# A change to a kernel

A Trainium2 kernel in Tile for eight cores. Each change is traced through the code before it is run; then its result is given, and at the end why.

## The inputs

From the reference program:

~~~python
kernel_name = 'mk_prb_d1_jaxref_r8_5c19c8'
~~~

The reference program's inputs, by name, type and shape, before any split over the cores:

~~~text
L0_attn_x: bfloat16 [2, 1024, 256]
L0_attn_Wq: bfloat16 [16, 256, 16]
L0_attn_bq: bfloat16 [16, 16]
L0_attn_Wk: bfloat16 [16, 256, 16]
L0_attn_bk: bfloat16 [16, 16]
L0_attn_Wv: bfloat16 [16, 256, 16]
L0_attn_bv: bfloat16 [16, 16]
L0_attn_Wo: bfloat16 [256, 256]
L0_attn_bo: bfloat16 [256]
L0_ffn_Wr: bfloat16 [256, 8]
L0_ffn_Wg: bfloat16 [8, 256, 256]
L0_ffn_Wu: bfloat16 [8, 256, 256]
L0_ffn_Wd: bfloat16 [8, 256, 256]
~~~

## The kernel

This version passes the check below.

~~~python
import concourse.bass as bass
import concourse.tile as tile
from concourse import mybir
from concourse.libnrt import PhysicalAddress, get_dma_mask_from_physical, logical_to_physical_core_id
F32, BF16, U32 = mybir.dt.float32, mybir.dt.bfloat16, mybir.dt.uint32
AF, ALU, AX = mybir.ActivationFunctionType, mybir.AluOpType, mybir.AxisListType
POOL = mybir.EngineType.Pool
ORDERED = {POOL, mybir.EngineType.PE, mybir.EngineType.Activation, mybir.EngineType.DVE, mybir.EngineType.SP}
SHIFT = 26.0
EPS = 1e-5
def input_shard_spec():
    grp = ("core_b", "hbm")
    return {
        "L0_attn_x": ("core_a", grp, None),
        "L0_attn_Wq": (grp, None, None),
        "L0_attn_bq": (grp, None),
        "L0_attn_Wk": (grp, None, None),
        "L0_attn_bk": (grp, None),
        "L0_attn_Wv": (grp, None, None),
        "L0_attn_bv": (grp, None),
    }
def bcast(ap, pos, n):
    a = list(ap.ap)
    a.insert(pos, [0, n])
    return bass.AP(tensor=ap.tensor, offset=ap.offset, ap=a)
def peers(arm):
    base = arm.logical - arm.logical % 8
    out = []
    for r in range(8):
        phys = logical_to_physical_core_id(base + r, arm.node_id_4, trn_type="TRN2")
        out.append((PhysicalAddress.from_phys(phys, node_id=arm.node_id_4), phys))
    return arm.logical % 8, out
def split_engines(mask, taken, n):
    mine = [e for e in range(16) if (mask & ~taken) >> e & 1][:n]
    assert len(mine) == n
    return sum(1 << e for e in mine)
def kernel(tc: tile.TileContext, ins: dict, outs: list) -> None:
    nc = tc.nc
    out = outs[0]
    x = ins["L0_attn_x"]
    with (
        tc.tile_pool(name="const", bufs=1) as cp,
        tc.tile_pool(name="work", bufs=2) as wp,
        tc.tile_pool(name="pt", bufs=4) as ptp,
        tc.tile_pool(name="ps_s", bufs=2, space=bass.MemoryType.PSUM) as ps_s,
        tc.tile_pool(name="ps_a", bufs=1, space=bass.MemoryType.PSUM) as ps_a,
        tc.tile_pool(name="ps_m", bufs=2, space=bass.MemoryType.PSUM) as ps_m,
        tc.tile_pool(name="ps_o", bufs=1, space=bass.MemoryType.PSUM) as ps_o,
    ):
        xT = [cp.tile([128, 4, 2, 128], BF16, name=f"xT{c}") for c in range(2)]
        y_rx = [cp.tile([128, 256], BF16, name=f"y_rx{c}") for c in range(2)]
        out_rx = cp.tile([128, 8, 2, 256], BF16, name="out_rx")
        nc.gpsimd.memset(out_rx[:, 0:4].bitcast(U32), 0)
        nc.vector.memset(out_rx[:, 4:8].bitcast(U32), 0)
        with (
            tc.collective(
                replica_groups=[list(range(8))],
                shared_outs=[xT[0][:], xT[1][:], y_rx[0][:], y_rx[1][:], out_rx[:]],
                sems=6,
            ) as cc,
            tc.manual_schedule(engines=ORDERED),
        ):
            body(tc, nc, cc, ins, out, cp, wp, ptp, ps_s, ps_a, ps_m, ps_o, xT, y_rx, out_rx)
def body(tc, nc, cc, ins, out, cp, wp, ptp, ps_s, ps_a, ps_m, ps_o, xT, y_rx, out_rx):
    s_x, s_y, s_o = cc.sems[0:2], cc.sems[2:4], cc.sems[4:6]
    x_sb = cp.tile([128, 2, 256], BF16, name="x_sb")
    nc.sync.dma_start(out=x_sb[:, 0, :], in_=ins["L0_attn_x"][0, 0:128, :])
    nc.scalar.dma_start(out=x_sb[:, 1, :], in_=ins["L0_attn_x"][0, 128:256, :])
    scr = cp.tile([128, 2], F32, name="scr")
    nc.vector.memset(scr[:], 1.0)
    nc.scalar.activation(out=scr[:, 0:1], in_=scr[:, 1:2], func=AF.Sqrt)
    wq = cp.tile([128, 2, 4, 32], BF16, name="wq")
    wk = cp.tile([128, 2, 4, 32], BF16, name="wk")
    wv = cp.tile([128, 2, 4, 16], BF16, name="wv")
    brow = cp.tile([1, 2, 4, 32], BF16, name="brow")
    ident = cp.tile([128, 128], BF16, name="ident")
    ones = cp.tile([128, 128], BF16, name="ones")
    qz = [cp.tile([128, 4, 512], BF16, name=f"qz{c}") for c in range(2)]
    nc.gpsimd.memset(wk[:].bitcast(U32), 0)
    nc.gpsimd.memset(wq[:].bitcast(U32), 0)
    nc.vector.memset(ones[:], 1.0)
    nc.gpsimd.affine_select(out=ident[:], in_=ones[:], pattern=[[1, 128]], compare_op=ALU.is_equal, fill=0.0, base=0, channel_multiplier=-1)
    nc.vector.memset(brow[:].bitcast(U32), 0)
    for c in range(2):
        nc.gpsimd.memset(qz[c][:].bitcast(U32), 0)
    vaug = cp.tile([128, 8, 4, 17], BF16, name="vaug")
    nc.vector.memset(vaug[:, :, :, 16:17], 1.0)
    iota8 = cp.tile([128, 8], F32, name="iota8")
    for e in range(8):
        nc.vector.memset(iota8[:, e:e + 1], float(e))
    nshift = cp.tile([128, 1], F32, name="nshift")
    nc.vector.memset(nshift[:], -SHIFT)
    wg, wu, wd = [], [], []
    wo = cp.tile([128, 2, 256], BF16, name="wo")
    bo = cp.tile([128, 256], BF16, name="bo")
    bv = cp.tile([128, 64], BF16, name="bv")
    wr = cp.tile([128, 2, 8], BF16, name="wr")
    def load_pair(lst, nm, e, gate=None):
        w = cp.tile([128, 4, 256], BF16, name=f"{nm}{e}")
        if gate is not None:
            nc.vector.tensor_copy(w[0:1, 0, 0:1], gate)
        nc.sync.dma_start(out=w[:], in_=ins[f"L0_ffn_{nm}"][e:e + 2, :, :].rearrange("e (k p) n -> p (e k) n", p=128))
        lst.extend([w[:, 0:2, :], w[:, 2:4, :]])
    load_pair(wg, "Wg", 0)
    load_pair(wu, "Wu", 0)
    for k in range(2):
        nc.scalar.dma_start(out=wq[:, k, :, 0:16], in_=ins["L0_attn_Wq"][:, k * 128:(k + 1) * 128, :].rearrange("h p d -> p h d"))
    nc.sync.dma_start(out=wr[:], in_=ins["L0_ffn_Wr"][:, :].rearrange("(k p) e -> p k e", p=128))
    for k in range(2):
        nc.sync.dma_start(out=wk[:, k, :, 0:16], in_=ins["L0_attn_Wk"][:, k * 128:(k + 1) * 128, :].rearrange("h p d -> p h d"))
    nc.sync.dma_start(out=brow[:, 0, :, 0:16], in_=ins["L0_attn_bq"][:, :].rearrange("(one h) d -> one h d", one=1))
    nc.sync.dma_start(out=brow[:, 1, :, 0:16], in_=ins["L0_attn_bk"][:, :].rearrange("(one h) d -> one h d", one=1))
    for k in range(2):
        nc.sync.dma_start(out=wv[:, k, :, :], in_=ins["L0_attn_Wv"][:, k * 128:(k + 1) * 128, :].rearrange("h p d -> p h d"))
    nc.sync.dma_start(out=bv[:], in_=bcast(ins["L0_attn_bv"][:, :].rearrange("h d -> (h d)"), 0, 128))
    stats = cp.tile([128, 2, 6], F32, name="stats")
    mv = cp.tile([128, 2, 2], F32, name="mv")
    rstd = cp.tile([128, 2], F32, name="rstd")
    nmean = cp.tile([128, 2], F32, name="nmean")
    xn = cp.tile([128, 2, 256], BF16, name="xn")
    xmine = cp.tile([128, 2, 2, 128], BF16, name="xmine")
    xr = cp.tile([128, 2, 2, 128], BF16, name="xr")
    def send_x(c):
        for arm in tc.SwitchCoreId([POOL], n=256):
            r, pa = peers(arm)
            me = pa[r][1]
            tr, taken = [], 0
            for g in range(4):
                to, phys = pa[r - r % 4 + g]
                m = split_engines(get_dma_mask_from_physical(me, phys), taken, 4)
                taken |= m
                tr.append(bass.RemoteDMATransfer(dma_engine_mask=m, srcs=[xmine[:, c]], dsts=[bass.Dst(xT[c][:, r % 4, :, :], rid=to.rid, pnc=to.pnc, write_sem=s_x[c].sem)]))
            cc.remote_dma_fused(tr)
    def norm_stats(t):
        nc.vector.bn_stats(stats[:, t, :], x_sb[:, t, :])
        nc.vector.bn_aggr(mv[:, t, :], stats[:, t, :])
        nc.vector.tensor_scalar(out=rstd[:, t:t + 1], in0=mv[:, t, 1:2], scalar1=EPS, scalar2=None, op0=ALU.add)
        nc.scalar.activation(out=rstd[:, t:t + 1], in_=rstd[:, t:t + 1], func=AF.Sqrt)
    def norm_apply(t):
        nc.vector.reciprocal(rstd[:, t:t + 1], rstd[:, t:t + 1])
        nc.vector.tensor_scalar(out=xn[:, t, :], in0=x_sb[:, t, :], scalar1=mv[:, t, 0:1], scalar2=rstd[:, t:t + 1], op0=ALU.subtract, op1=ALU.mult)
    def turn(dst, src, t, copy):
        p = ps_m.tile([128, 2, 128], BF16, tag="m")
        for k in range(2):
            nc.tensor.transpose(p[:, k, :], src[:, t, k * 128:(k + 1) * 128], ident[:])
        copy(dst[:, t], p[:])
    norm_stats(0)
    norm_stats(1)
    norm_apply(0)
    norm_apply(1)
    turn(xmine, xn, 0, nc.vector.tensor_copy)
    send_x(0)
    turn(xmine, xn, 1, nc.vector.tensor_copy)
    send_x(1)
    nc.vector.tensor_scalar(out=nmean[:], in0=mv[:, :, 0], scalar1=-1.0, scalar2=None, op0=ALU.mult)
    nc.scalar.activation(out=scr[:, 0:1], in_=scr[:, 1:2], func=AF.Exp)
    for t in range(2):
        turn(xr, x_sb, t, nc.scalar.copy)
    pl = ps_m.tile([128, 3, 8], F32, tag="m")
    for c in range(2):
        for k in range(2):
            nc.tensor.matmul(pl[:, c, :], lhsT=xr[:, c, k, :], rhs=wr[:, k, :], start=(k == 0), stop=(k == 1))
    for k in range(2):
        nc.tensor.matmul(pl[:, 2, :], lhsT=ones[:], rhs=wr[:, k, :], start=(k == 0), stop=(k == 1))
    pb = ps_o.tile([128, 2], F32, tag="mo")
    for j in range(2):
        nc.tensor.matmul(pb[:, j:j + 1], lhsT=brow[:, j, :, :], rhs=ones[0:1, 0:1], start=True, stop=True)
    cs = cp.tile([128, 8], F32, name="cs")
    nc.vector.tensor_copy(cs[:], pl[:, 2, :])
    bqf = cp.tile([128, 2], F32, name="bqf")
    nc.vector.tensor_copy(bqf[:], pb[:])
    lg = cp.tile([128, 2, 8], F32, name="lg")
    for c in range(2):
        nc.vector.scalar_tensor_tensor(out=lg[:, c, :], in0=cs[:], scalar=nmean[:, c:c + 1], in1=pl[:, c, :], op0=ALU.mult, op1=ALU.add)
    for c in range(2):
        nc.vector.tensor_scalar(out=lg[:, c, :], in0=lg[:, c, :], scalar1=rstd[:, c:c + 1], scalar2=None, op0=ALU.mult)
    top = cp.tile([128, 2, 8], F32, name="top")
    idx = cp.tile([128, 2, 8], U32, name="idx")
    for c in range(2):
        nc.vector.max_with_indices(out_max=top[:, c, :], out_indices=idx[:, c, :], in_=lg[:, c, :])
    idf = cp.tile([128, 2, 2], F32, name="idf")
    wt = cp.tile([128, 2, 2], F32, name="wt")
    nc.vector.tensor_tensor(out=wt[:, :, 1], in0=top[:, :, 1], in1=top[:, :, 0], op=ALU.subtract)
    nc.scalar.activation(out=wt[:, :, 1], in_=wt[:, :, 1], func=AF.Exp)
    nc.vector.tensor_copy(idf[:], idx[:, :, 0:2])
    den = cp.tile([128, 2], F32, name="den")
    nc.vector.tensor_scalar(out=den[:], in0=wt[:, :, 1], scalar1=1.0, scalar2=2.0, op0=ALU.add, op1=ALU.mult)
    nc.vector.reciprocal(wt[:, :, 0], den[:])
    nc.vector.tensor_tensor(out=wt[:, :, 1], in0=wt[:, :, 1], in1=wt[:, :, 0], op=ALU.mult)
    we = cp.tile([128, 2, 8], F32, name="we")
    we2 = cp.tile([128, 2, 8], F32, name="we2")
    web = cp.tile([128, 2, 8], BF16, name="web")
    for c in range(2):
        nc.vector.tensor_scalar(out=we[:, c, :], in0=iota8[:], scalar1=idf[:, c, 0:1], scalar2=wt[:, c, 0:1], op0=ALU.is_equal, op1=ALU.mult)
        nc.vector.tensor_scalar(out=we2[:, c, :], in0=iota8[:], scalar1=idf[:, c, 1:2], scalar2=wt[:, c, 1:2], op0=ALU.is_equal, op1=ALU.mult)
    nc.vector.tensor_tensor(out=web[:], in0=we[:], in1=we2[:], op=ALU.add)
    wb = cp.tile([128, 8, 256], BF16, name="wb")
    def make_wb(q):
        pw = ps_m.tile([128, 2, 256], F32, tag="m")
        for j in range(2):
            for c in range(2):
                nc.tensor.matmul(pw[:, j, c * 128:(c + 1) * 128], lhsT=web[:, c, 2 * q + j:2 * q + j + 1].to_broadcast([128, 128]), rhs=ident[:], start=True, stop=True)
        nc.scalar.copy(wb[:, 2 * q:2 * q + 2, :], pw[:])
    kT = cp.tile([128, 4, 2, 128], BF16, name="kT")
    qT = [cp.tile([128, 512], BF16, name=f"qT{c}") for c in range(2)]
    def do_k(c):
        p = ps_m.tile([128, 512], F32, tag="m")
        for k in range(2):
            nc.tensor.matmul(p[:], lhsT=wk[:, k, :, :], rhs=xT[c][:, :, k, :], start=(k == 0), stop=(k == 1))
        nc.scalar.activation(out=kT[:, :, c, :], in_=p[:].rearrange("p (g t) -> p g t", g=4), func=AF.Identity, bias=bqf[:, 1:2])
    def do_q(c):
        p = ps_m.tile([128, 512], F32, tag="m")
        for k in range(2):
            nc.tensor.matmul(p[:], lhsT=wq[:, k, :, :], rhs=xT[c][:, :, k, :], start=(k == 0), stop=(k == 1))
        nc.vector.tensor_scalar(out=qT[c][:], in0=p[:], scalar1=bqf[:, 0:1], scalar2=None, op0=ALU.add)
    def spread_q(c, hs):
        for h in hs:
            nc.vector.tensor_copy(qz[c][32 * h:32 * h + 32, h, :], qT[c][32 * h:32 * h + 32, :])
    def do_v(c):
        p = ps_m.tile([128, 4, 64], F32, tag="m")
        for g in range(4):
            for k in range(2):
                nc.tensor.matmul(p[:, g, :], lhsT=xT[c][:, g, k, :], rhs=wv[:, k, :, :], start=(k == 0), stop=(k == 1))
        nc.vector.tensor_tensor(out=vaug[:].rearrange("p (g c) h e -> p g c h e", c=2)[:, :, c, :, 0:16], in0=p[:].rearrange("p g (h d) -> p g h d", h=4), in1=bcast(bv[:].rearrange("p (h d) -> p h d", h=4), 1, 4), op=ALU.add)
    mo = ps_o.tile([128, 2, 256], F32, tag="mo")
    state = {"first": True}
    def acc_mo(c, lhsT, rhs):
        nc.tensor.matmul(mo[:, c, :], lhsT=lhsT, rhs=rhs, start=state["first"], stop=True, skip_group_check=True)
        state["first"] = False
    def moe_up(e, m):
        p = ps_m.tile([128, 2, 256], F32, tag="m")
        for k in range(2):
            nc.tensor.matmul(p[:, 0, :], lhsT=wg[e][:, k, m * 128:(m + 1) * 128], rhs=xmine[:, :, k, :], start=(k == 0), stop=(k == 1))
        for k in range(2):
            nc.tensor.matmul(p[:, 1, :], lhsT=wu[e][:, k, m * 128:(m + 1) * 128], rhs=xmine[:, :, k, :], start=(k == 0), stop=(k == 1))
        th = wp.tile([128, 256], BF16, tag="th")
        nc.scalar.activation(out=th[:], in_=p[:, 0, :], func=AF.Tanh, scale=0.5)
        h = wp.tile([128, 256], F32, tag="h")
        nc.vector.scalar_tensor_tensor(out=h[:], in0=th[:], scalar=1.0, in1=p[:, 0, :], op0=ALU.add, op1=ALU.mult)
        a = wp.tile([128, 256], BF16, tag="a")
        nc.vector.scalar_tensor_tensor(out=a[:], in0=h[:], scalar=14.0, in1=p[:, 1, :], op0=ALU.min, op1=ALU.mult)
        aw = wp.tile([128, 256], BF16, tag="aw", bufs=4)
        nc.gpsimd.tensor_tensor(out=aw[:], in0=a[:], in1=wb[:, e, :], op=ALU.mult)
        return aw
    def moe_down(e, m, a):
        for c in range(2):
            acc_mo(c, a[:, c * 128:(c + 1) * 128], wd[e][:, m, :])
    accs = {}
    def scores(c, kb, h0, hs, i0):
        n = 4 - i0
        st = 512 if hs == 2 else n * 128
        s = ps_s.tile([128, hs, st], F32, tag="s")
        for hh in range(hs):
            nc.tensor.matmul(s[:, hh, 0:n * 128], lhsT=kT[:, kb // 2, kb % 2, :], rhs=qz[c][:, h0 + hh, i0 * 128:512], start=True, stop=True)
        p = ptp.tile([128, hs, n * 128], BF16, tag="p")
        nc.scalar.activation(out=p[:], in_=s[:, :, 0:n * 128], func=AF.Exp, bias=nshift[:], scale=0.25)
        if 2 * i0 + c == kb:
            nc.gpsimd.affine_select(out=p[:, :, 0:128], in_=p[:, :, 0:128], pattern=[[0, hs], [1, 128]], compare_op=ALU.is_ge, fill=0.0, base=0, channel_multiplier=-1)
        return p
    def pv(c, kb, h0, hs, i0, p):
        first = c not in accs
        if first:
            accs[c] = ps_a.tile([128, 4, 68], F32, tag="acc", name=f"acc{c}")
        for hh in range(hs):
            h = h0 + hh
            for i in range(4 - i0):
                nc.tensor.matmul(accs[c][:, i0 + i, h * 17:(h + 1) * 17], lhsT=p[:, hh, i * 128:(i + 1) * 128], rhs=vaug[:, kb, h, :], start=first, stop=True, skip_group_check=True)
                first = False
    def send_y(c):
        a4 = accs[c][:].rearrange("p i (h e) -> p (i h) e", e=17)
        rec = wp.tile([128, 16], F32, tag="rec")
        nc.vector.reciprocal(rec[:], a4[:, :, 16])
        y = wp.tile([128, 4, 64], BF16, tag="y")
        nc.vector.tensor_tensor(out=y[:].rearrange("p i (h d) -> p (i h) d", d=16), in0=a4[:, :, 0:16], in1=bcast(rec[:], 2, 16), op=ALU.mult)
        for arm in tc.SwitchCoreId([POOL], n=256):
            r, pa = peers(arm)
            me = pa[r][1]
            g = r % 4
            tr, taken = [], 0
            for i in range(4):
                to, phys = pa[r - g + i]
                m = split_engines(get_dma_mask_from_physical(me, phys), taken, 4)
                taken |= m
                tr.append(bass.RemoteDMATransfer(dma_engine_mask=m, srcs=[y[:, i, :]], dsts=[bass.Dst(y_rx[c][:, 64 * g:64 * g + 64], rid=to.rid, pnc=to.pnc, write_sem=s_y[c].sem)]))
            cc.remote_dma_fused(tr)
    ov = out.rearrange("b (g c p) d -> p (b g) c d", g=4, c=2)
    out_sb = cp.tile([128, 2, 256], BF16, name="out_sb")
    xbo = cp.tile([128, 2, 256], F32, name="xbo")
    def project(c):
        cc.wait_inc(s_y[c], 16, acquire=[y_rx[c][:]])
        p = ps_m.tile([128, 2, 128], BF16, tag="m")
        for k in range(2):
            nc.tensor.transpose(p[:, k, :], y_rx[c][:, k * 128:(k + 1) * 128], ident[:])
        yT = wp.tile([128, 2, 128], BF16, tag="yT")
        nc.vector.tensor_copy(yT[:], p[:])
        for k in range(2):
            acc_mo(c, yT[:, k, :], wo[:, k, :])
    def finish(c):
        nc.vector.tensor_tensor(out=out_sb[:, c, :], in0=mo[:, c, :], in1=xbo[:, c, :], op=ALU.add)
        for arm in tc.SwitchCoreId([POOL], n=256):
            r, pa = peers(arm)
            me = pa[r][1]
            to, phys = pa[0]
            m = split_engines(get_dma_mask_from_physical(me, phys), 0, 8)
            cc.remote_dma_fused([bass.RemoteDMATransfer(dma_engine_mask=m, srcs=[out_sb[:, c, :]], dsts=[bass.Dst(out_rx[:, r, c, :], rid=to.rid, pnc=to.pnc, write_sem=s_o[c].sem)])])
            if r == 0:
                cc.wait_inc(s_o[c], 64, acquire=[out_rx[:]])
        nc.sync.dma_start(out=ov[:, :, c, :], in_=out_rx[:, :, c, :])
    steps = []
    for c in range(2):
        for kb in range(7 + c):
            i0 = max(0, (kb - c + 1) // 2)
            hs = 2 if i0 < 2 else 4
            for h0 in range(0, 4, hs):
                steps.append((c, kb, h0, hs, i0))
    last_e = max(i for i, st in enumerate(steps) if st[0] == 0)
    todo = [(e, m) for e in range(8) for m in range(2)]
    pend = []
    def moe_next(lag=2):
        if todo:
            e, m = todo.pop(0)
            pend.append((e, m, moe_up(e, m)))
        if pend and (len(pend) > lag or not todo):
            moe_down(*pend.pop(0))
    make_wb(0)
    moe_next(9)
    moe_next(9)
    for c in range(2):
        cc.wait_inc(s_x[c], 16, acquire=[xT[c][:]])
        if c == 0:
            do_q(0)
            do_k(0)
            spread_q(0, range(4))
            load_pair(wd, "Wd", 0, gate=xT[0][0:1, 0, 0, 0:1])
            live = [scores(*steps[0])]
            live.append(scores(*steps[1]))
            for e in range(2, 8, 2):
                load_pair(wg, "Wg", e)
                load_pair(wu, "Wu", e)
                load_pair(wd, "Wd", e)
                if e == 4:
                    nc.sync.dma_start(out=bo[:], in_=bcast(ins["L0_attn_bo"][:], 0, 128))
            nc.sync.dma_start(out=wo[:], in_=ins["L0_attn_Wo"][:, :].rearrange("(k p) n -> p k n", p=128))
            make_wb(1)
            do_v(0)
    do_k(1)
    do_v(1)
    n = len(steps)
    n_pieces = len(todo)
    span = n - 3
    for i, st in enumerate(steps):
        if (i + 1) * n_pieces // span > i * n_pieces // span:
            moe_next()
        pv(*st, live[i])
        if i == last_e:
            send_y(0)
        if i + 2 < n:
            live.append(scores(*steps[i + 2]))
        if i in (1, 2):
            make_wb(i + 1)
        if i == 4:
            do_q(1)
        if i in (5, 6):
            spread_q(1, (2 * i - 10, 2 * i - 9))
        if i == last_e - 2:
            nc.gpsimd.tensor_tensor(out=xbo[:], in0=x_sb[:], in1=bcast(bo[:], 1, 2), op=ALU.add)
        if i == last_e + 5:
            project(0)
    while pend:
        moe_next()
    send_y(1)
    finish(0)
    project(1)
    finish(1)
~~~

## The check

Each version is built for the chip and then run in the instruction-level simulator with its race detector on. The run must end, and the outputs must be finite and agree with the reference within bounds. A version can fail by a data race, a semaphore race, a deadlock, NaN or inf, wrong values, a read of memory that it has not written, or a refusal by the build. The simulator fills memory that was never written with NaN and refuses most reads of bytes that still belong to an earlier tile. Tile gives a tile its slot at its first write; tiles of one tag take their slots in the order in which the code first writes them, while other ready work may be reordered; a deadlock over slots is found when the kernel is built.

## Change 1, to the kernel above

~~~diff
--- before.py
+++ after.py
@@ -76,8 +76,8 @@
     ident = cp.tile([128, 128], BF16, name="ident")
     ones = cp.tile([128, 128], BF16, name="ones")
     qz = [cp.tile([128, 4, 512], BF16, name=f"qz{c}") for c in range(2)]
+    nc.gpsimd.memset(wq[:].bitcast(U32), 0)
     nc.gpsimd.memset(wk[:].bitcast(U32), 0)
-    nc.gpsimd.memset(wq[:].bitcast(U32), 0)
     nc.vector.memset(ones[:], 1.0)
     nc.gpsimd.affine_select(out=ident[:], in_=ones[:], pattern=[[1, 128]], compare_op=ALU.is_equal, fill=0.0, base=0, channel_multiplier=-1)
     nc.vector.memset(brow[:].bitcast(U32), 0)
@@ -90,6 +90,8 @@
         nc.vector.memset(iota8[:, e:e + 1], float(e))
     nshift = cp.tile([128, 1], F32, name="nshift")
     nc.vector.memset(nshift[:], -SHIFT)
+    eps = cp.tile([128, 1], F32, name="eps")
+    nc.vector.memset(eps[:], EPS)
     wg, wu, wd = [], [], []
     wo = cp.tile([128, 2, 256], BF16, name="wo")
     bo = cp.tile([128, 256], BF16, name="bo")
@@ -103,9 +105,9 @@
         lst.extend([w[:, 0:2, :], w[:, 2:4, :]])
     load_pair(wg, "Wg", 0)
     load_pair(wu, "Wu", 0)
+    nc.scalar.dma_start(out=wr[:], in_=ins["L0_ffn_Wr"][:, :].rearrange("(k p) e -> p k e", p=128))
     for k in range(2):
         nc.scalar.dma_start(out=wq[:, k, :, 0:16], in_=ins["L0_attn_Wq"][:, k * 128:(k + 1) * 128, :].rearrange("h p d -> p h d"))
-    nc.sync.dma_start(out=wr[:], in_=ins["L0_ffn_Wr"][:, :].rearrange("(k p) e -> p k e", p=128))
     for k in range(2):
         nc.sync.dma_start(out=wk[:, k, :, 0:16], in_=ins["L0_attn_Wk"][:, k * 128:(k + 1) * 128, :].rearrange("h p d -> p h d"))
     nc.sync.dma_start(out=brow[:, 0, :, 0:16], in_=ins["L0_attn_bq"][:, :].rearrange("(one h) d -> one h d", one=1))
@@ -134,8 +136,7 @@
     def norm_stats(t):
         nc.vector.bn_stats(stats[:, t, :], x_sb[:, t, :])
         nc.vector.bn_aggr(mv[:, t, :], stats[:, t, :])
-        nc.vector.tensor_scalar(out=rstd[:, t:t + 1], in0=mv[:, t, 1:2], scalar1=EPS, scalar2=None, op0=ALU.add)
-        nc.scalar.activation(out=rstd[:, t:t + 1], in_=rstd[:, t:t + 1], func=AF.Sqrt)
+        nc.scalar.activation(out=rstd[:, t:t + 1], in_=mv[:, t, 1:2], func=AF.Sqrt, bias=eps[:])
     def norm_apply(t):
         nc.vector.reciprocal(rstd[:, t:t + 1], rstd[:, t:t + 1])
         nc.vector.tensor_scalar(out=xn[:, t, :], in0=x_sb[:, t, :], scalar1=mv[:, t, 0:1], scalar2=rstd[:, t:t + 1], op0=ALU.subtract, op1=ALU.mult)
@@ -144,56 +145,6 @@
         for k in range(2):
             nc.tensor.transpose(p[:, k, :], src[:, t, k * 128:(k + 1) * 128], ident[:])
         copy(dst[:, t], p[:])
-    norm_stats(0)
-    norm_stats(1)
-    norm_apply(0)
-    norm_apply(1)
-    turn(xmine, xn, 0, nc.vector.tensor_copy)
-    send_x(0)
-    turn(xmine, xn, 1, nc.vector.tensor_copy)
-    send_x(1)
-    nc.vector.tensor_scalar(out=nmean[:], in0=mv[:, :, 0], scalar1=-1.0, scalar2=None, op0=ALU.mult)
-    nc.scalar.activation(out=scr[:, 0:1], in_=scr[:, 1:2], func=AF.Exp)
-    for t in range(2):
-        turn(xr, x_sb, t, nc.scalar.copy)
-    pl = ps_m.tile([128, 3, 8], F32, tag="m")
-    for c in range(2):
-        for k in range(2):
-            nc.tensor.matmul(pl[:, c, :], lhsT=xr[:, c, k, :], rhs=wr[:, k, :], start=(k == 0), stop=(k == 1))
-    for k in range(2):
-        nc.tensor.matmul(pl[:, 2, :], lhsT=ones[:], rhs=wr[:, k, :], start=(k == 0), stop=(k == 1))
-    pb = ps_o.tile([128, 2], F32, tag="mo")
-    for j in range(2):
-        nc.tensor.matmul(pb[:, j:j + 1], lhsT=brow[:, j, :, :], rhs=ones[0:1, 0:1], start=True, stop=True)
-    cs = cp.tile([128, 8], F32, name="cs")
-    nc.vector.tensor_copy(cs[:], pl[:, 2, :])
-    bqf = cp.tile([128, 2], F32, name="bqf")
-    nc.vector.tensor_copy(bqf[:], pb[:])
-    lg = cp.tile([128, 2, 8], F32, name="lg")
-    for c in range(2):
-        nc.vector.scalar_tensor_tensor(out=lg[:, c, :], in0=cs[:], scalar=nmean[:, c:c + 1], in1=pl[:, c, :], op0=ALU.mult, op1=ALU.add)
-    for c in range(2):
-        nc.vector.tensor_scalar(out=lg[:, c, :], in0=lg[:, c, :], scalar1=rstd[:, c:c + 1], scalar2=None, op0=ALU.mult)
-    top = cp.tile([128, 2, 8], F32, name="top")
-    idx = cp.tile([128, 2, 8], U32, name="idx")
-    for c in range(2):
-        nc.vector.max_with_indices(out_max=top[:, c, :], out_indices=idx[:, c, :], in_=lg[:, c, :])
-    idf = cp.tile([128, 2, 2], F32, name="idf")
-    wt = cp.tile([128, 2, 2], F32, name="wt")
-    nc.vector.tensor_tensor(out=wt[:, :, 1], in0=top[:, :, 1], in1=top[:, :, 0], op=ALU.subtract)
-    nc.scalar.activation(out=wt[:, :, 1], in_=wt[:, :, 1], func=AF.Exp)
-    nc.vector.tensor_copy(idf[:], idx[:, :, 0:2])
-    den = cp.tile([128, 2], F32, name="den")
-    nc.vector.tensor_scalar(out=den[:], in0=wt[:, :, 1], scalar1=1.0, scalar2=2.0, op0=ALU.add, op1=ALU.mult)
-    nc.vector.reciprocal(wt[:, :, 0], den[:])
-    nc.vector.tensor_tensor(out=wt[:, :, 1], in0=wt[:, :, 1], in1=wt[:, :, 0], op=ALU.mult)
-    we = cp.tile([128, 2, 8], F32, name="we")
-    we2 = cp.tile([128, 2, 8], F32, name="we2")
-    web = cp.tile([128, 2, 8], BF16, name="web")
-    for c in range(2):
-        nc.vector.tensor_scalar(out=we[:, c, :], in0=iota8[:], scalar1=idf[:, c, 0:1], scalar2=wt[:, c, 0:1], op0=ALU.is_equal, op1=ALU.mult)
-        nc.vector.tensor_scalar(out=we2[:, c, :], in0=iota8[:], scalar1=idf[:, c, 1:2], scalar2=wt[:, c, 1:2], op0=ALU.is_equal, op1=ALU.mult)
-    nc.vector.tensor_tensor(out=web[:], in0=we[:], in1=we2[:], op=ALU.add)
     wb = cp.tile([128, 8, 256], BF16, name="wb")
     def make_wb(q):
         pw = ps_m.tile([128, 2, 256], F32, tag="m")
@@ -201,6 +152,7 @@
             for c in range(2):
                 nc.tensor.matmul(pw[:, j, c * 128:(c + 1) * 128], lhsT=web[:, c, 2 * q + j:2 * q + j + 1].to_broadcast([128, 128]), rhs=ident[:], start=True, stop=True)
         nc.scalar.copy(wb[:, 2 * q:2 * q + 2, :], pw[:])
+        have_wb.add(q)
     kT = cp.tile([128, 4, 2, 128], BF16, name="kT")
     qT = [cp.tile([128, 512], BF16, name=f"qT{c}") for c in range(2)]
     def do_k(c):
@@ -237,14 +189,82 @@
         nc.scalar.activation(out=th[:], in_=p[:, 0, :], func=AF.Tanh, scale=0.5)
         h = wp.tile([128, 256], F32, tag="h")
         nc.vector.scalar_tensor_tensor(out=h[:], in0=th[:], scalar=1.0, in1=p[:, 0, :], op0=ALU.add, op1=ALU.mult)
-        a = wp.tile([128, 256], BF16, tag="a")
+        a = wp.tile([128, 256], BF16, tag="a", bufs=4)
         nc.vector.scalar_tensor_tensor(out=a[:], in0=h[:], scalar=14.0, in1=p[:, 1, :], op0=ALU.min, op1=ALU.mult)
+        return a
+    def moe_weigh(e, a):
         aw = wp.tile([128, 256], BF16, tag="aw", bufs=4)
         nc.gpsimd.tensor_tensor(out=aw[:], in0=a[:], in1=wb[:, e, :], op=ALU.mult)
         return aw
     def moe_down(e, m, a):
         for c in range(2):
             acc_mo(c, a[:, c * 128:(c + 1) * 128], wd[e][:, m, :])
+    todo = [(e, m) for e in range(8) for m in range(2)]
+    raw, pend = [], []
+    have_wb = set()
+    def weigh():
+        while raw and raw[0][0] // 2 in have_wb:
+            e, m, a = raw.pop(0)
+            pend.append((e, m, moe_weigh(e, a)))
+    def moe_next(lag=2):
+        if todo:
+            e, m = todo.pop(0)
+            raw.append((e, m, moe_up(e, m)))
+        weigh()
+        if pend and (len(pend) > lag or not todo):
+            moe_down(*pend.pop(0))
+    pl = ps_a.tile([128, 3, 8], F32, tag="acc")
+    norm_stats(0)
+    norm_stats(1)
+    norm_apply(0)
+    norm_apply(1)
+    for t in range(2):
+        turn(xr, x_sb, t, nc.scalar.copy)
+    nc.scalar.activation(out=scr[:, 0:1], in_=rstd[:, 0:1], func=AF.Exp)
+    turn(xmine, xn, 0, nc.vector.tensor_copy)
+    send_x(0)
+    turn(xmine, xn, 1, nc.vector.tensor_copy)
+    send_x(1)
+    for c in range(2):
+        for k in range(2):
+            nc.tensor.matmul(pl[:, c, :], lhsT=xr[:, c, k, :], rhs=wr[:, k, :], start=(k == 0), stop=(k == 1))
+    for k in range(2):
+        nc.tensor.matmul(pl[:, 2, :], lhsT=ones[:], rhs=wr[:, k, :], start=(k == 0), stop=(k == 1))
+    nc.vector.tensor_scalar(out=nmean[:], in0=mv[:, :, 0], scalar1=-1.0, scalar2=None, op0=ALU.mult)
+    cs = cp.tile([128, 8], F32, name="cs")
+    nc.vector.tensor_copy(cs[:], pl[:, 2, :])
+    lg = cp.tile([128, 2, 8], F32, name="lg")
+    for c in range(2):
+        nc.vector.scalar_tensor_tensor(out=lg[:, c, :], in0=cs[:], scalar=nmean[:, c:c + 1], in1=pl[:, c, :], op0=ALU.mult, op1=ALU.add)
+    for c in range(2):
+        nc.vector.tensor_scalar(out=lg[:, c, :], in0=lg[:, c, :], scalar1=rstd[:, c:c + 1], scalar2=None, op0=ALU.mult)
+    top = cp.tile([128, 2, 8], F32, name="top")
+    idx = cp.tile([128, 2, 8], U32, name="idx")
+    for c in range(2):
+        nc.vector.max_with_indices(out_max=top[:, c, :], out_indices=idx[:, c, :], in_=lg[:, c, :])
+    idf = cp.tile([128, 2, 2], F32, name="idf")
+    moe_next(9)
+    wt = cp.tile([128, 2, 2], F32, name="wt")
+    nc.vector.tensor_tensor(out=wt[:, :, 1], in0=top[:, :, 1], in1=top[:, :, 0], op=ALU.subtract)
+    nc.scalar.activation(out=wt[:, :, 1], in_=wt[:, :, 1], func=AF.Exp)
+    nc.vector.tensor_copy(idf[:], idx[:, :, 0:2])
+    den = cp.tile([128, 2], F32, name="den")
+    nc.vector.tensor_scalar(out=den[:], in0=wt[:, :, 1], scalar1=1.0, scalar2=2.0, op0=ALU.add, op1=ALU.mult)
+    nc.vector.reciprocal(wt[:, :, 0], den[:])
+    nc.vector.tensor_tensor(out=wt[:, :, 1], in0=wt[:, :, 1], in1=wt[:, :, 0], op=ALU.mult)
+    moe_next(9)
+    pb = ps_s.tile([128, 2], F32, tag="s")
+    for j in range(2):
+        nc.tensor.matmul(pb[:, j:j + 1], lhsT=brow[:, j, :, :], rhs=ones[0:1, 0:1], start=True, stop=True)
+    bqf = cp.tile([128, 2], F32, name="bqf")
+    nc.vector.tensor_copy(bqf[:], pb[:])
+    we = cp.tile([128, 2, 8], F32, name="we")
+    we2 = cp.tile([128, 2, 8], F32, name="we2")
+    web = cp.tile([128, 2, 8], BF16, name="web")
+    for c in range(2):
+        nc.vector.tensor_scalar(out=we[:, c, :], in0=iota8[:], scalar1=idf[:, c, 0:1], scalar2=wt[:, c, 0:1], op0=ALU.is_equal, op1=ALU.mult)
+        nc.vector.tensor_scalar(out=we2[:, c, :], in0=iota8[:], scalar1=idf[:, c, 1:2], scalar2=wt[:, c, 1:2], op0=ALU.is_equal, op1=ALU.mult)
+    nc.vector.tensor_tensor(out=web[:], in0=we[:], in1=we2[:], op=ALU.add)
     accs = {}
     def scores(c, kb, h0, hs, i0):
         n = 4 - i0
@@ -314,22 +334,11 @@
             for h0 in range(0, 4, hs):
                 steps.append((c, kb, h0, hs, i0))
     last_e = max(i for i, st in enumerate(steps) if st[0] == 0)
-    todo = [(e, m) for e in range(8) for m in range(2)]
-    pend = []
-    def moe_next(lag=2):
-        if todo:
-            e, m = todo.pop(0)
-            pend.append((e, m, moe_up(e, m)))
-        if pend and (len(pend) > lag or not todo):
-            moe_down(*pend.pop(0))
-    make_wb(0)
-    moe_next(9)
-    moe_next(9)
     for c in range(2):
         cc.wait_inc(s_x[c], 16, acquire=[xT[c][:]])
         if c == 0:
+            do_k(0)
             do_q(0)
-            do_k(0)
             spread_q(0, range(4))
             load_pair(wd, "Wd", 0, gate=xT[0][0:1, 0, 0, 0:1])
             live = [scores(*steps[0])]
@@ -341,7 +350,8 @@
                 if e == 4:
                     nc.sync.dma_start(out=bo[:], in_=bcast(ins["L0_attn_bo"][:], 0, 128))
             nc.sync.dma_start(out=wo[:], in_=ins["L0_attn_Wo"][:, :].rearrange("(k p) n -> p k n", p=128))
-            make_wb(1)
+            make_wb(0)
+            weigh()
             do_v(0)
     do_k(1)
     do_v(1)
@@ -356,7 +366,7 @@
             send_y(0)
         if i + 2 < n:
             live.append(scores(*steps[i + 2]))
-        if i in (1, 2):
+        if i in (0, 1, 2):
             make_wb(i + 1)
         if i == 4:
             do_q(1)
~~~

### Trace

1. Hunks, in order.
 - The Pool memsets of `wq` and `wk` swap.
 - A new `eps` [128,1] F32 in pool `const`, filled by a DVE memset.
 - The `wr` load moves from the SP queue to the ACT queue, ahead of the `wq` loads.
 - `norm_stats` drops the DVE add and passes `bias=eps[:]` to Sqrt.
 - The norm and router block moves below the MoE helpers. Its `pl` goes from tag `m` to `ps_a` tag `acc`, and `pb` from `ps_o` tag `mo` to `ps_s` tag `s`. The warm-up Exp reads `rstd`, and the `xr` turns come before the `xmine` turns.
 - `make_wb` records `q` in `have_wb`. `moe_up` returns `a` (tag `a`, now `bufs=4`), and `moe_weigh` and `weigh` do the Pool multiply through a `raw` list.
 - Two `moe_next(9)` calls are interleaved with the router.
 - `do_k(0)` goes before `do_q(0)`. `make_wb(0)` plus `weigh()` replaces `make_wb(1)`, and the loop calls `make_wb(i + 1)` for i in (0, 1, 2).

2. Swap of memsets. The `wq` DMA on ACT and the `wk` DMA on SP each overlap their own memset in bytes, and Tile tracks that write-after-write. Either order on Pool serves both.

3. `eps`. `nc.vector.memset(eps[:], EPS)` stands before every call of `norm_stats`. The Trainium skill gives ACTIVATE as `func(scale * in + bias)` with a per-partition bias pointer, so the result is sqrt(var + 1e-5), the old value. `in_=mv[:, t, 1:2]` is written by `bn_aggr` in the line above, and `rstd` is then fully written by ACT before `reciprocal`.

4. `wr` on ACT. It is a plain load without cast or transpose, as before. Its readers are the `pl` matmuls, which come later. ACT then issues the `wq` loads, which wait for a Pool memset that depends on nothing from ACT, so that queue does not stall for ever.

5. Names used by closures. `make_wb` uses `have_wb` and `web`; `do_k` and `do_q` use `bqf`. All are locals of `body`, assigned before the first calls: `have_wb = set()` before the router, `bqf` and `web` inside it, and the first `make_wb(0)` inside `for c in range(2)`. `moe_next(9)` in the router calls `moe_up` and `weigh`, defined above it. `weigh` reads only `raw` and `have_wb`. `moe_up` needs `wg[0]`, `wu[0]` and `xmine`; both load pairs were issued early, and both halves of `xmine` are written by the two `turn(xmine, ...)` lines before. No unbound name remains.

6. Does the moved `pl` collide with `accs`? `ps_a` has one slot. `pl` is first written by the router matmuls, and its last readers are the `scalar_tensor_tensor` lines for `lg`. `accs[0]` is first written in `pv` at i=0, behind them in program order, so the release precedes that write. `scalar_tensor_tensor` has `cs` in SBUF and only `pl` in PSUM, so the rule of one PSUM tensor input holds.

7. Accumulation in `pl`. Groups c=0, c=1 and slot 2 run one after another, each finished before the next `start`, so clearing the bank's bits harms no open group. The first `pv` of c=0 has `start=True`, which clears bits left by `pl` over the whole bank on all four quadrants; later columns overwrite first, then add.

8. `pb` in tag `s`. Two slots of 4 KiB each: hs=2 gives 2·512·4 = 4096 B, hs=4 with n=2 gives 4·256·4 = 4096 B. `pb` takes slot 0, the first scores tile slot 1, and the second scores tile waits for `bqf`'s copy, which DVE reaches without needing scores. Bank total: 4 (`ps_s`) + 1 + 2 + 1 = 8, unchanged. `mo` now has its tag alone, so its first write has nothing to wait for.

9. Tag `m`, two slots. The sequence is xr0, xr1, xmine0, xmine1, up(0,0), up(0,1), do_k(0), do_q(0), make_wb(0), do_v(0). Each tile is read by ACT or DVE inside the helper that writes it, before the next helper's first write in code order. With all five engines in `ORDERED`, every wait points backward in the code, so no cycle arises here.

10. The warm-up Exp. `in_=rstd[:, 0:1]` is read after `norm_apply(0)`, so the bytes are written. Can it overflow? The value is 1/sqrt(var + 1e-5), at most about 316, and Exp overflows fp32 above about 88, which needs a row deviation under about 0.011. The input generator is not printed; rows of ordinary scale give about e. `scr[:, 0:1]` feeds nothing afterwards. A small residual risk only. `norm_apply(1)` writes the other column.

11. The MoE lists, by hand. After the two early calls, `raw` holds (0,0) and (0,1), with `have_wb` empty, so nothing is weighed and `pend` stays empty; `todo` has 14. Two tiles of tag `a` are live against four slots. `make_wb(0)` sets q=0, and `weigh()` moves both to `pend`, reading `wb[:, 0, :]`, which `make_wb(0)` wrote as `wb[:, 0:2, :]`.

12. The loop counts. For c=0, kb 0..2 give two steps each and kb 3..6 one each: 10. For c=1, kb 0..3 give two each and kb 4..7 one each: 12. So n=22, `last_e`=9, `span`=19, `n_pieces`=14. Pieces fire at i=1 (14·2//19 = 1), 2, 4, 5, 6, 8 and so on, the fourteenth by i=18.
 - i=1: (1,0), with 1//2 = 0 in `have_wb`; `pend` becomes 3 > 2, so (0,0) goes down, with `wd[0]` loaded.
 - i=2: (1,1).
 - i=4: (2,0), needing q=1, made at i=0.
 - (4,0), the seventh piece, needs q=2, made at i=1; (6,0) needs q=3, made at i=2.
 
 So `raw` empties on every call, and `while pend` leaves nothing in `raw`.

13. Slot of `aw`: four buffers, at most three in `pend` before one is consumed by `moe_down`, whose PE reads come before the next allocation. Tag `a` in the loop: `a` is read on Pool right after it is written. Both stay under the limit.

14. Pool order. The multiplies for e=0 used to stand before `cc.wait_inc(s_x[0])`; now they follow it and the first scores. Pool still issues both `send_x` before either wait, on every core, so no core waits on an unsent shard. The semaphores, their increments of 16 and the `acquire` lists are untouched. The `send_x` sources, `xmine`, are never rewritten, so the remote reads have no later writer.

15. `mo` start. The first `acc_mo` is `moe_down(0,0)` at i=1, c=0, `start=True`, clearing the whole bank; c=1 follows without it and overwrites its 256 columns, since the bits are clear. `project(0)` comes at i=14, long after.

16. `do_k(0)` before `do_q(0)`: both read `xT[0]` after the wait, and `scores` needs `kT`, `qz`. `wb`, `kT` and `qT` are separate const tiles. Growth is one `eps` and two 512 B tiles, small.

17. Weighing. No fault was found that the printed lines support. The riskiest new access is the Pool read `wb[:, e, :]` in `moe_weigh`, deferred past the router; `while raw and raw[0][0] // 2 in have_wb` closes it, together with `make_wb(i + 1)` at i in (0, 1, 2). The remaining doubt is the unseen input scale for the warm-up Exp and slot bookkeeping in the builder. The forecast is a pass.

Verdict before the run: it passes the check (chance of passing: 90 in 100).

### Result

The version passed the check.

## Why change 1 passed

A near version read memory that it had not written, or went out of bounds:

~~~text
concourse.bass_interp.WorkerFailure: Worker process crashed during simulation: 4 (exit code 1), 5 (exit code 1), 7 (exit code 1)
Worker 4 raised RuntimeError: Attempt to read data for sbuf tensor wb_188 (id: 38) accessed memory that's uninitialized
(The other workers' errors are in this exception's `raised`, and on stderr.)
~~~

From that version to this one:

~~~diff
--- before.py
+++ after.py
@@ -153,4 +153,5 @@
                 nc.tensor.matmul(pw[:, j, c * 128:(c + 1) * 128], lhsT=web[:, c, 2 * q + j:2 * q + j + 1].to_broadcast([128, 128]), rhs=ident[:], start=True, stop=True)
         nc.scalar.copy(wb[:, 2 * q:2 * q + 2, :], pw[:])
+        have_wb.add(q)
     kT = cp.tile([128, 4, 2, 128], BF16, name="kT")
     qT = [cp.tile([128, 512], BF16, name=f"qT{c}") for c in range(2)]
@@ -191,4 +192,6 @@
         a = wp.tile([128, 256], BF16, tag="a", bufs=4)
         nc.vector.scalar_tensor_tensor(out=a[:], in0=h[:], scalar=14.0, in1=p[:, 1, :], op0=ALU.min, op1=ALU.mult)
+        return a
+    def moe_weigh(e, a):
         aw = wp.tile([128, 256], BF16, tag="aw", bufs=4)
         nc.gpsimd.tensor_tensor(out=aw[:], in0=a[:], in1=wb[:, e, :], op=ALU.mult)
@@ -198,9 +201,15 @@
             acc_mo(c, a[:, c * 128:(c + 1) * 128], wd[e][:, m, :])
     todo = [(e, m) for e in range(8) for m in range(2)]
-    pend = []
+    raw, pend = [], []
+    have_wb = set()
+    def weigh():
+        while raw and raw[0][0] // 2 in have_wb:
+            e, m, a = raw.pop(0)
+            pend.append((e, m, moe_weigh(e, a)))
     def moe_next(lag=2):
         if todo:
             e, m = todo.pop(0)
-            pend.append((e, m, moe_up(e, m)))
+            raw.append((e, m, moe_up(e, m)))
+        weigh()
         if pend and (len(pend) > lag or not todo):
             moe_down(*pend.pop(0))
@@ -343,4 +352,5 @@
             nc.sync.dma_start(out=wo[:], in_=ins["L0_attn_Wo"][:, :].rearrange("(k p) n -> p k n", p=128))
             make_wb(0)
+            weigh()
             do_v(0)
     do_k(1)
~~~

The version holds because no Pool multiply by `wb` can be written ahead of the copy that fills its part of `wb`. The two `moe_next(9)` calls now stand inside the router, before `web` exists and before `make_wb(0)`.

In the near version those calls reached `nc.gpsimd.tensor_tensor(out=aw[:], in0=a[:], in1=wb[:, e, :], op=ALU.mult)` inside `moe_up`, with expert 0 of `wb` unwritten. Its message says so: "sbuf tensor wb_188 (id: 38) accessed memory that's uninitialized". Tile orders a read after a writer only if the code has already issued that writer, so nothing made the read wait. The message is what that rule predicts.

Here `moe_up` ends at `return a`, and the multiply sits in `moe_weigh`, which runs only under `while raw and raw[0][0] // 2 in have_wb`. `have_wb.add(q)` follows the `nc.scalar.copy` into `wb`. The two early pieces wait in `raw` until the new `weigh()` after `make_wb(0)`.

In the loop, q=1, 2, 3 are made at i=0, 1, 2, and their first users (2,0), (4,0), (6,0) come at i=4, 9, 14. The kernel before the change was protected by `make_wb(0)` standing before its two `moe_next(9)` calls.

The trace in hindsight. The forecast was right and for the real cause: step 11 decided it, with step 12's counts, which recount correctly (22 steps, span 19, 14 pieces).

Step 5 is false in "`weigh` reads only `raw` and `have_wb`": its body also uses `pend` and `moe_weigh`, both defined before the first call.

Step 14 misplaces the waits in "Pool still issues both `send_x` before either wait": the sends do stand first in the code, but by default `cc.wait_inc` executes nothing on Pool; this core's later reads and writes of the `acquire` buffers wait. Its "no core waits on an unsent shard" is false as worded: a core can wait before a peer has sent, and what holds is that no `send_x` stands behind such a wait. Its "increments of 16" fits `s_x` and `s_y`; `s_o` is awaited at 64. The diff touches none of these.

Step 10 rested on unprinted input ranges. The pass settles that doubt and step 17's slot bookkeeping for this check; on a chip, not run.

To carry over. When calls are moved ahead of the producer of a tile they read, list every operand read inside the helper and check that its writer is already issued. For a deferred list, check that its guard names exactly the part written and that something drains it.
